# A change to a kernel

A Trainium2 kernel in raw Bass. Each change is traced through the code before it is run; then its result is given, and at the end why.

## The inputs

The reference program's inputs, by name, type and shape:

~~~text
x: float32 [4, 512, 256]
ctx_1024: float32 [4, 512, 256]
fside_BxSxS2_0: float32 [4, 512, 512]
mask_BxS2_ik0: int32 [4, 512]
g_xattn: float32 [2]
g_ffn: float32 [2]
L0_xattn_WQ_w: float32 [256, 256]
L0_xattn_WQ_b: float32 [256]
L0_xattn_WK_w: float32 [256, 256]
L0_xattn_WK_b: float32 [256]
L0_xattn_WV_w: float32 [256, 256]
L0_xattn_WV_b: float32 [256]
L0_xattn_WO_w: float32 [256, 256]
L0_xattn_WO_b: float32 [256]
L0_ffn_w_q: float32 [256, 512]
L0_ffn_w_k: float32 [256, 512]
L0_ffn_w_gate: float32 [256, 64]
L0_ffn_value_experts: float32 [8, 8, 256, 64]
L0_ffn_output_experts: float32 [8, 8, 64, 256]
L1_xattn_ln_gamma: float32 [256]
L1_xattn_ln_beta: float32 [256]
L1_xattn_w_q: float32 [256, 1024]
L1_xattn_w_kv: float32 [256, 2048]
L1_xattn_w_out: float32 [1024, 256]
L1_xattn_b_out: float32 [256]
L1_xattn_gate: float32 [1]
L1_ffn_w_q: float32 [2048, 256]
L1_ffn_keys: float32 [8, 64, 2, 128]
L1_ffn_expert_down: float32 [4096, 256]
L1_ffn_expert_up: float32 [4096, 256]
L1_ffn_norm_w: float32 [256]
~~~

## The kernel

This version passes the check below. Parts that the changes do not touch are left out, as marked.

~~~python
from contextlib import ExitStack
import numpy as np
import concourse.bass as bass
from concourse import mybir
F32 = mybir.dt.float32
BF16 = mybir.dt.bfloat16
I32 = mybir.dt.int32
U32 = mybir.dt.uint32
ALU = mybir.AluOpType
ACT = mybir.ActivationFunctionType
AX = mybir.AxisListType
P = 128
B, S, D = 4, 512, 256
QT = S // P
# ... lines 15 to 20 left out
        self.sem = ctx.enter_context(nc.semaphore(name))
# ... lines 22 to 49 left out
        g, qt, j, _ = self.unit(u)
# ... lines 51 to 63 left out
EHI, ELO = 128, 32
def build(nc, a, out):
    with ExitStack() as ctx:
        def sb(name, shape, dt=F32):
            return ctx.enter_context(nc.sbuf_tensor(name, shape, dt))
        def sem(name):
            return ctx.enter_context(nc.semaphore(name))
        banks = ctx.enter_context(nc.psum_tensor("banks", [P, 8, 512], F32))
# ... lines 72 to 75 left out
        m["ident"] = sb("ident", [P, P])
# ... lines 77 to 84 left out
        s = {n: sem(n) for n in ("x_loaded", "identity_made", "wb_loaded",
# ... lines 86 to 89 left out
        m["A.dve_took"] = sem("A_dve_took")
# ... lines 91 to 104 left out
    at = [0]
    region = m[key]
    def take(*shape):
        n = int(np.prod(shape))
        v = region[:, at[0]:at[0] + n]
        at[0] += n
        if len(shape) == 2:
            v = v.rearrange("p (a b) -> p a b", b=shape[1])
        elif len(shape) == 3:
            v = v.rearrange("p (a b c) -> p a b c", b=shape[1], c=shape[2])
        return v
# ... lines 116 to 154 left out
    def __init__(self, nc, ctx, m, name, take, second=None, tiles=QT, xstage=None, staged_used=None, kept=1):
# ... lines 156 to 191 left out
        half, base = self.tiles // 2, 2 * self.tiles
# ... lines 193 to 228 left out
def c_attention(nc, a, m):
    A = C_
    s, v = m["s"], weight_views(m)
    banks, ident, x = m["banks"], m["ident"], m["x"]
# ... lines 233 to 237 left out
    take = carve(m)
    DK, T, PAIR = A.dk, A.tiles, 2
    NS, ON = 4, 12
    STEPS = T * QT
# ... lines 242 to 245 left out
    prob = take(NS * PAIR, S)
    onorm = take(ON, S)
    y, bo = take(2, D), take(D)
    low, rowsum, rinv = take(NS, PAIR), take(NS, PAIR), take(NS, PAIR)
    CW, HALF = 512, P // 2
    with ExitStack() as ctx:
# ... lines 252 to 258 left out
        p_ready, rinv_ready, normed = sig("probs_ready", 2 * STEPS), sig("rinv_ready", STEPS), sig("probs_normalised", STEPS)
        t_made = sig("probs_transposed", 2 * STEPS)
        pt0_ready, pt1_ready = sig("pT_first_ready", STEPS), sig("pT_second_ready", STEPS)
        av_made, on_ready = sig("av_made", T), sig("onorm_ready", T)
# ... lines 263 to 272 left out
        with nc.Block() as block:
# ... lines 274 to 297 left out
            def _(eng):
# ... lines 299 to 345 left out
                def scores(b, t, u, n, i):
# ... lines 347 to 349 left out
                    if n + i >= 2:
                        eng.wait_ge(p_ready.sem, p_ready.at(0, 2 * (n + i - 1)))
# ... lines 352 to 371 left out
                def weigh(b, t):
# ... lines 373 to 380 left out
                    last.then_inc(av_made.sem, 1)
# ... lines 382 to 393 left out
                eng.wait_ge(s["identity_made"], 2)
# ... lines 395 to 479 left out
            def _(eng):
                def spread_probs(n, j):
                    if j == 0:
                        eng.wait_ge(low_ready.sem, low_ready.at(0, n + 1))
                        if n >= NS:
                            eng.wait_ge(t_made.sem, t_made.at(0, 2 * (n - NS + 1)))
                            eng.wait_ge(rinv_ready.sem, rinv_ready.at(0, n - NS + 1))
                    eng.activation(prob[:, n % NS * PAIR + j, :], SB[n % 2][:, j, :], ACT.Exp,
                                   bias=low[:, n % NS, j:j + 1], accum_out=rowsum[:, n % NS, j:j + 1]
                                   ).then_inc(p_ready.sem, 1)
                def take_probs(n):
                    eng.wait_ge(t_made.sem, t_made.at(0, 2 * n + 1))
                    tile, qt = divmod(n, QT)
                    if qt == 0 and tile >= 2:
                        eng.wait_ge(av_made.sem, av_made.at(0, tile - 1))
                    eng.activation(pT[:, tile % 2 * PAIR * QT:(tile % 2 + 1) * PAIR * QT, qt * P:qt * P + HALF],
                                   TB[0].rearrange("p (k q) -> p k q", q=HALF), ACT.Copy).then_inc(pt0_ready.sem, 1)
                def take_values(b, c, kt, bank):
                    eng.wait_ge(v_made.sem, v_made.at(b, c * QT + kt + 1))
                    if c == 1:
                        if b:
                            eng.wait_ge(av_made.sem, av_made.at(b - 1, T))
                    elif b:
                        eng.wait_ge(av_made.sem, av_made.at(b - 1, T // 2))
# ... lines 504 to 512 left out
                def take_out(b, t):
                    eng.wait_ge(av_made.sem, av_made.at(b, t + 1))
                    if b >= 1 and t >= 4:
                        eng.wait_ge(out_made.sem, out_made.at(b - 1, QT))
                    eng.activation(onorm[:, (b * T + t) % ON, :], FB[0], ACT.Copy).then_inc(on_ready.sem, 1)
                for b, t, u, n in bursts():
                    if b == B - 1 and (t, u) == (5, 0):
                        stage_tile(eng, m, 0)
                    if b == B - 1 and (t, u) == (T - 1, 0):
                        eng.wait_ge(e.xt_made.sem, e.xt_made.at(0, 1))
                        for c in range(KC):
                            last = eng.activation(e.xnT[0][:, c, :], FB[1][:, c * P:(c + 1) * P], ACT.Copy,
                                                  scale=m["cols"][:, 8 + c:9 + c])
# ... lines 526 to 563 left out
            def _(eng):
# ... lines 565 to 575 left out
                def take_queries(b, t):
# ... lines 577 to 579 left out
                    eng.tensor_scalar(qT[:, t % 2, :], FB[1], DK ** -0.5, None, ALU.mult).then_inc(q_ready.sem, 1)
                def lowest(n):
                    eng.wait_ge(s_made.sem, s_made.at(0, n + 1))
                    if n >= NS:
                        eng.wait_ge(p_ready.sem, p_ready.at(0, 2 * (n - NS + 1)))
                    eng.tensor_reduce(low[:, n % NS, :], SB[n % 2], AX.X, ALU.max, negate=True).then_inc(low_ready.sem, 1)
                def normalise(n):
                    eng.wait_ge(p_ready.sem, p_ready.at(0, 2 * n + 2))
                    eng.reciprocal(rinv[:, n % NS, :], rowsum[:, n % NS, :]).then_inc(rinv_ready.sem, 1)
                    eng.wait_ge(rinv_ready.sem, rinv_ready.at(0, n + 1))
                    for j in range(PAIR):
                        one = prob[:, n % NS * PAIR + j, :]
                        last = eng.tensor_scalar(one, one, rinv[:, n % NS, j:j + 1], None, ALU.mult)
                    last.then_inc(normed.sem, 1)
                def take_probs(n):
                    eng.wait_ge(t_made.sem, t_made.at(0, 2 * n + 2))
                    tile, qt = divmod(n, QT)
                    if qt == 0 and tile >= 2:
                        eng.wait_ge(av_made.sem, av_made.at(0, tile - 1))
# ... lines 599 to 650 left out
def b_attention(nc, a, m):
    A = B_
    s, v = m["s"], weight_views(m)
    banks, ident, x = m["banks"], m["ident"], m["x"]
# ... lines 655 to 659 left out
    take, wide, spare = carve(m), carve(m, "wc"), carve(m, "wab")
    DK, T, PAIR = A.dk, A.tiles, 2
    HALF = P // 2
    NS, NG = 3, 3
    STEPS, VU, GE = T * QT, QT * HB, A.groups * EB
# ... lines 665 to 671 left out
    prob, pT = take(NS * PAIR, S), take(PAIR, QT, S)
    scaled = take(NG, EB * DK)
    low, rowsum, rinv = take(NS, PAIR), take(NS, PAIR), take(NS, PAIR)
# ... lines 675 to 687 left out
    with ExitStack() as ctx:
# ... lines 689 to 698 left out
        p_ready, rinv_ready, normed = sig("probs_ready", STEPS), sig("rinv_ready", STEPS), sig("probs_gated", STEPS)
        t_made, pt0_ready, pt1_ready = sig("probs_transposed", STEPS), sig("pT_first_ready", STEPS), sig("pT_second_ready", STEPS)
        av_made, ot_ready = sig("av_made", T), sig("onT_ready", T)
# ... lines 702 to 712 left out
        with nc.Block() as block:
            @block.sync
            def _(eng):
                g = A_.groups - 1
                eng.wait_ge(m["A.dve_took"], m["A.multiplied"])
# ... lines 718 to 729 left out
            def _(eng):
# ... lines 731 to 738 left out
                for g in range(A.groups):
# ... lines 740 to 743 left out
                    eng.tensor_copy(pickers[:, g * EB:(g + 1) * EB, :].rearrange("p e (j k) -> p e j k", j=2),
                                    ident[:, g * 2 * EB:(g + 1) * 2 * EB].rearrange("p (j e) -> p e j", j=2)
                                    .unsqueeze(3).to_broadcast([P, EB, 2, DK])).then_inc(consts, 1)
# ... lines 747 to 752 left out
            def _(eng):
# ... lines 754 to 811 left out
                def values(b, units):
                    for n in units:
# ... lines 814 to 825 left out
                        for kc in range(KC):
                            last = eng.matmul(value_bank(b, n), xnT[:, kc, t * P:(t + 1) * P],
                                              w_val[:, kc, h * EB * DK:(h + 1) * EB * DK],
                                              start=(kc == 0), stop=(kc == KC - 1))
                        last.then_inc(val_made.sem, 1)
                def scores(b, t, i, qt, n):
# ... lines 832 to 838 left out
                    for j in range(PAIR):
                        r = slice(j * DK, (j + 1) * DK)
# ... lines 841 to 843 left out
                def turn_probs(qt, n):
# ... lines 845 to 848 left out
                    for j in range(PAIR):
                        for kt in range(qt + 1):
                            for half in range(2):
                                r, at = slice(half * HALF, (half + 1) * HALF), (j * (qt + 1) + kt) * HALF
                                last = eng.transpose(TB[half][:, at:at + HALF],
                                                     prob[r, n % NS * PAIR + j, kt * P:(kt + 1) * P], ident[r, r])
                    last.then_inc(t_made.sem, 1)
                def weigh(b, t):
# ... lines 857 to 869 left out
                    for kt in range(QT):
                        for j in range(PAIR):
                            h = t * PAIR + j
                            last = eng.matmul(FB[j * DK:(j + 1) * DK, kt * P:], vtok[:, kt, h * DK:(h + 1) * DK],
                                              pT[:, j, kt, kt * P:], start=(kt == 0), stop=(kt == QT - 1))
                    last.then_inc(av_made.sem, 1)
# ... lines 876 to 955 left out
            def _(eng):
# ... lines 957 to 962 left out
                def squash_gates(b):
# ... lines 964 to 966 left out
                    eng.activation(gates, FB[:, 0:QT * 64].rearrange("p (a e) -> p a e", e=EB), ACT.Exp, scale=-1.0
# ... lines 968 to 973 left out
                def take_queries(b, t):
# ... lines 975 to 977 left out
                    eng.activation(qT[:, t % 2, :], FB, ACT.Copy, scale=-(DK ** -0.5)).then_inc(q_ready.sem, 1)
# ... lines 979 to 985 left out
                def spread_probs(qt, n):
                    L = P * (qt + 1)
                    eng.wait_ge(low_ready.sem, low_ready.at(0, n + 1))
                    if n >= NS:
                        eng.wait_ge(rinv_ready.sem, rinv_ready.at(0, n - NS + 1))
                    for j in range(PAIR):
                        one = prob[:, n % NS * PAIR + j, 0:L]
                        last = eng.activation(one, one, ACT.Exp, bias=low[:, n % NS, j:j + 1], scale=-1.0,
                                              accum_out=rowsum[:, n % NS, j:j + 1])
                    last.then_inc(p_ready.sem, 1)
                def take_probs(qt, n):
                    eng.wait_ge(t_made.sem, t_made.at(0, n + 1))
                    if n >= QT:
                        eng.wait_ge(av_made.sem, av_made.at(0, n // QT))
# ... lines 1000 to 1002 left out
                def take_out(b, t):
                    eng.wait_ge(av_made.sem, av_made.at(b, t + 1))
# ... lines 1005 to 1037 left out
            def _(eng):
                def pick_experts(b):
                    wide_best = best.unsqueeze(2).to_broadcast([P, VU, EB])
                    wide_rev = rev.unsqueeze(1).to_broadcast([P, VU, EB])
# ... lines 1042 to 1047 left out
                    eng.reciprocal(gates, gates).then_inc(pick.sem, 1)
# ... lines 1049 to 1051 left out
                    eng.tensor_tensor(hit, gates, top.unsqueeze(2).to_broadcast([P, VU, EB]), ALU.is_equal
# ... lines 1053 to 1062 left out
                def scale_values(b, n):
# ... lines 1064 to 1069 left out
                    eng.tensor_tensor(scaled[:, n % NG, :].rearrange("p (k e) -> p k e", e=EB),
                                      value_bank(b, n).rearrange("p (k e) -> p k e", e=EB),
                                      gm[:, t * HB + h, :].unsqueeze(1).to_broadcast([P, DK, EB]), ALU.mult
                                      ).then_inc(val_scaled.sem, 1)
                def sum_values(b, n):
                    h, t = VALUES[n]
                    eng.wait_ge(val_scaled.sem, val_scaled.at(b, n + 1))
                    if n == 0 and b:
                        eng.wait_ge(av_made.sem, av_made.at(b - 1, T))
                    eng.tensor_reduce(vtok[:, t, h * DK:(h + 1) * DK],
# ... lines 1080 to 1087 left out
                def lowest(qt, n):
                    L = P * (qt + 1)
                    eng.wait_ge(s_made.sem, s_made.at(0, n + 1))
                    if n >= NS:
                        eng.wait_ge(t_made.sem, t_made.at(0, n - NS + 1))
                        eng.wait_ge(p_ready.sem, p_ready.at(0, n - NS + 1))
                    for j in range(PAIR):
                        last = eng.tensor_tensor_reduce(prob[:, n % NS * PAIR + j, 0:L], SB[j][:, 0:L], cneg[:, S - L:S],
                                                        1.0, 3.0e38, ALU.add, ALU.min, low[:, n % NS, j:j + 1])
                    last.then_inc(low_ready.sem, 1)
                def gate_probs(b, t, qt, n):
                    L = P * (qt + 1)
                    eng.wait_ge(p_ready.sem, p_ready.at(0, n + 1))
                    eng.reciprocal(rinv[:, n % NS, :], rowsum[:, n % NS, :]).then_inc(rinv_ready.sem, 1)
                    eng.wait_ge(rinv_ready.sem, rinv_ready.at(0, n + 1))
                    for j in range(PAIR):
                        one, h = prob[:, n % NS * PAIR + j, 0:L], t * PAIR + j
                        last = eng.tensor_scalar(one, one, rinv[:, n % NS, j:j + 1],
                                                 top_gate[:, b % 2, qt * HB + h:qt * HB + h + 1], ALU.mult, ALU.mult)
                    last.then_inc(normed.sem, 1)
                def take_probs(qt, n):
                    eng.wait_ge(t_made.sem, t_made.at(0, n + 1))
                    if n >= QT:
                        eng.wait_ge(av_made.sem, av_made.at(0, n // QT))
# ... lines 1112 to 1178 left out
def a_attention(nc, a, m):
    A = A_
    s, v = m["s"], weight_views(m)
    banks, ident, x = m["banks"], m["ident"], m["x"]
    SB, TB = [banks[:, j, :] for j in range(4)], banks[:, 4:6, :]
    OB, MB = banks[:, 6, :], banks[:, 7, :]
    wq, wk, wv, wo, bo = (v["A." + w] for w in ("wq", "wk", "wv", "wo", "bo"))
    gate = m["gates"][:, 0:1]
    take, big1, big2, wide = carve(m), carve(m, "big1"), carve(m, "big2"), carve(m, "wc")
    GH, DK, G, STRIP, HALF = A.group, A.dk, A.groups, A.strip, P // 2
    PER = G * QT
    LAST = B * PER
    ctxT, braw = big2(KC, B * S), big2(QT, S)
    vtok = [big1(QT, A.heads, STRIP) for _ in range(2)]
    onorm, whole = m["A.onorm"], [big1(KC, S), m["A.last_whole"]]
    pT = [wide(GH, QT, 2 * P) for _ in range(2)]
    xstage = take(QT, D)
    prob = take(2, GH, S)
    qs, ks = take(G, S), take(G, S)
    qc, kc_ = take(2, S), take(2, S)
    oT = big1(S)
    rows = [big1(2, S), take(2, S)]
    mm, bt = take(S), take(S)
    xnT = big1(KC, S)
# ... lines 1203 to 1209 stand in the diff
    scale = DK ** -0.5
    OUT_AT = (5, 6, 10, 12)
    def slot(n):
        b, i = divmod(n, PER)
        more = b + 1 < B
        if i % QT == 3:
            return ("mult", (n - 7) // QT) if n >= 7 and (n - 7) // QT < B * G else None
# ... lines 1217 to 1221 left out
            return ("out", b - 1, OUT_AT.index(i))
        if more and i in (2, 13):
            return ("k" if i == 2 else "q", b + 1, 0)
        if more and i in (8, 9):
            return ("x", b + 1, i - 8)
        if more and i in (4, 14):
# ... lines 1228 to 1233 stand in the diff
    MADE = {job: n + 1 for n, job in enumerate(JOBS)}
    ON_ACT = ("x", "v")
    TOOK = {}
    for on_act in (True, False):
        for n, job in enumerate(job for job in JOBS if (job[0] in ON_ACT) == on_act):
            TOOK[job] = n + 1
    with ExitStack() as ctx:
        def sem(name):
            return ctx.enter_context(nc.semaphore("A_" + name))
# ... lines 1243 to 1246 left out
        mask_loaded, bias_loaded = sem("mask_loaded"), [sem(f"bias_loaded_{t}") for t in range(QT)]
        stat_step, root_step, staged = sem("stat_step"), sem("root_step"), sem("xn_staged")
        row_step, fold_step, fold_first = sem("row_step"), sem("fold_step"), sem("fold_first_step")
        ones_made = sem("ones_made")
        job_made, act_took, dve_took = sem("job_made"), sem("act_took"), m["A.dve_took"]
        m["A.multiplied"] = TOOK[("mult", B * G - 1)]
# ... lines 1253 to 1259 stand in the diff
            return (act_took if job[0] in ON_ACT else dve_took), TOOK[job]
        def bank_free(eng, job):
            sem_, count = took(JOBS[MADE[job] - 2])
            eng.wait_ge(sem_, count)
        ROWS, FOLD = 5, 4
        def fold_at(b, t):
            return FOLD * (QT * b + t) if b else FOLD * t
        def fold_rows(eng, b):
# ... lines 1268 to 1270 left out
            if b >= 2:
                eng.wait_ge(dve_took, TOOK[("k", b - 2, 1)])
# ... lines 1273 to 1279 left out
            eng.tensor_scalar(rows[b % 2][:, 1, :], mm, scale, -scale, ALU.mult, ALU.add).then_inc(row_step, 1)
            eng.tensor_scalar(mcol, mzero, -1.0, 1.0, ALU.mult, ALU.add).then_inc(row_step, 1)
        def fold_bias(eng, b, t, done, n, keep, scratch):
# ... lines 1283 to 1286 left out
            if b >= 2:
                eng.wait_ge(low_ready, GH * PER * (b - 1))
# ... lines 1289 to 1309 left out
        with nc.Block() as block:
            @block.sync
            def _(eng):
                tokens = a["x"].rearrange("b (t p) d -> p (b t) d", p=P)
                context = a["ctxT"].rearrange("(c p) n -> p c n", p=P)
                def load_mask(b):
                    if b:
                        eng.wait_ge(row_step, ROWS * b)
                    eng.dma_start(mraw, a["mask"][b].rearrange("(a k) -> a k", a=1).to_broadcast([P, S])).then_inc(mask_loaded, 16)
                    eng.dma_start(mcraw, a["mask.cols"][b]).then_inc(mask_loaded, 16)
                def load_bias(b, t):
                    eng.dma_start(braw[:, t, :], a["bias"][b].rearrange("(t p) k -> p t k", p=P)[:, t, :]
                                  ).then_inc(bias_loaded[t], 16)
                def move(whole, spread, job, b, t):
                    eng.wait_ge(dve_took, TOOK[job])
                    if b:
                        eng.wait_ge(s_made, PER * (b - 1) + 2 * QT * (t + 1))
                    for g in (2 * t, 2 * t + 1):
                        for j in range(GH):
                            if b or g:
                                r = (g % 2 * GH + j) * DK
                                eng.dma_start(spread[STRIP * j:STRIP * j + DK, g, :], whole[r:r + DK, t, :]
                                              ).then_inc(strips[g], 16)
                def compact(b, g):
                    eng.wait_ge(dve_took, TOOK[("mult", G * b + g)])
                    if b >= 2:
                        eng.wait_ge(job_made, MADE[("out", b - 2, QT - 1)])
                    for j in range(GH):
                        r = (g % 2 * GH + j) * DK
                        eng.dma_start(whole[b % 2][r:r + DK, g // 2, :], onorm[STRIP * j:STRIP * j + DK, g % 2, :]
                                      ).then_inc(compacted[g], 16)
                eng.dma_start(x[:, 0:QT, :], tokens[:, 0:QT, :]).then_inc(s["x_first_loaded"], 16)
                eng.dma_start(m["gates"][:, 0:5], a["scalars"].rearrange("(a n) -> a n", a=1).to_broadcast([P, 5])
# ... lines 1343 to 1355 left out
                eng.dma_start(bo, a["L0_xattn_WO_b"].rearrange("(a n) -> a n", a=1).to_broadcast([P, D])).then_inc(wo_loaded, 16)
# ... lines 1357 to 1361 left out
                for b in range(B):
# ... lines 1363 to 1371 left out
                    if b:
                        compact(b - 1, G - 1)
# ... lines 1374 to 1383 left out
            def _(eng):
                def stage_x(b):
                    eng.wait_ge(root_step, ROOT * (b + 1))
                    eng.wait_ge(s["x_loaded"], 16)
                    eng.wait_ge(job_made, MADE[("x", b - 1, 1)])
# ... lines 1389 to 1398 left out
                    for t in range(QT):
                        xt = x[:, b * QT + t, :]
                        eng.tensor_tensor(xt, xt, shift, ALU.add).then_inc(shifted, 1)
                eng.memset(ident[:, :], 0.0).then_inc(s["identity_made"], 1)
                eng.wait_ge(s["identity_made"], 1)
                eng.affine_select(out=ident[:, :], in_=ident[:, :], compare_op=ALU.not_equal, fill=1.0,
# ... lines 1405 to 1410 stand in the diff
                fold_rows(eng, 1)
                for b in range(1, B):
                    find_root(eng, b)
                    stage_x(b)
                    if b == 1:
                        shift_x(0)
# ... lines 1417 to 1424 left out
            def _(eng):
                def keys_first():
                    eng.wait_ge(wk_loaded, 16)
                    eng.wait_ge(ctx_first, 16)
                    for kc in range(KC):
                        for j in range(GH):
                            last = eng.matmul(SB[0][STRIP * j:STRIP * (j + 1), :], wk[:, kc, DK * j:DK * j + STRIP],
                                              ctxT[:, kc, 0:S], start=(kc == 0), stop=(kc == KC - 1))
                    last.then_inc(job_made, 1)
                def queries_first():
                    eng.wait_ge(wq_loaded, 16)
                    eng.wait_ge(act_took, TOOK[("x", 0, 1)])
                    for kc in range(KC):
                        for j in range(GH):
                            last = eng.matmul(SB[3][STRIP * j:STRIP * (j + 1), :], wq[:, kc, DK * j:DK * j + STRIP],
                                              xnT[:, kc, :], start=(kc == 0), stop=(kc == KC - 1))
                    last.then_inc(job_made, 1)
                def turn_x(b, c, bank):
                    eng.wait_ge(staged, QT if b == 0 else QT + b)
                    if b:
                        eng.wait_ge(job_made, MADE[("q", b - 1, 1)])
                        bank_free(eng, ("x", b, c))
                    for t in range(QT):
                        last = eng.transpose(bank[:, t * P:(t + 1) * P], xstage[:, t, c * P:(c + 1) * P], ident[:, :])
                    last.then_inc(job_made, 1)
                def queries(b, t, bank):
                    if bank is MB and b + t:
                        bank_free(eng, ("q", b, t))
                    eng.wait_ge(act_took, TOOK[("x", b, 1)])
# ... lines 1454 to 1456 left out
                    last.then_inc(job_made, 1)
                def keys(b, t, bank):
                    if bank is MB:
# ... lines 1460 to 1465 left out
                    last.then_inc(job_made, 1)
                def values(b, c, bank):
                    if bank is MB:
# ... lines 1469 to 1476 left out
                    last.then_inc(job_made, 1)
                def constant():
                    bank_free(eng, ("const",))
                    eng.wait_ge(cols_loaded, 16)
                    eng.wait_ge(wo_loaded, 32)
                    for kc in range(KC):
# ... lines 1483 to 1497 stand in the diff
                        for g in range(G):
                            eng.wait_ge(compacted[g], 16 * GH * (b + 1))
                    for kc in range(KC):
                        last = eng.matmul(bank[:, 0:D], whole[b % 2][:, kc, t * P:(t + 1) * P], wo[:, kc, :],
                                          start=(kc == 0), stop=(kc == KC - 1))
                    last.then_inc(job_made, 1)
                def keep_busy(bank, times):
                    for _ in range(times):
                        eng.matmul(bank, ident[:, :], m["wab"][:, 0:512], start=True, stop=True)
                def scores(n):
                    b, i = divmod(n, PER)
                    g, qt = divmod(i, QT)
                    if n == 0:
                        eng.wait_ge(dve_took, TOOK[("qg",)])
                    elif qt == 0:
                        eng.wait_ge(strips[g], strips_at(b, g))
                    if n:
                        eng.wait_ge(low_ready, GH * n)
                    for j in range(GH):
                        r = slice(STRIP * j, STRIP * j + DK)
                        last = eng.matmul(SB[j], qs[r, g, qt * P:(qt + 1) * P], ks[r, g, :], start=True, stop=True)
                    last.then_inc(s_made, 1)
                def turn_probs(n, pair):
                    eng.wait_ge(p_ready, GH * n + 2 * pair + 2)
# ... lines 1522 to 1526 left out
                    for j in range(2):
                        for kt in range(QT):
                            for half in range(2):
                                r, at = slice(half * HALF, (half + 1) * HALF), (j * QT + kt) * HALF
                                last = eng.transpose(TB[:, half, at:at + HALF],
                                                     prob[r, n % 2, 2 * pair + j, kt * P:(kt + 1) * P], ident[r, r])
                    last.then_inc(t_made, 1)
                def weigh(p, part):
                    b, g = divmod(p // 2, G)
                    if part == 0:
                        eng.wait_ge(pt_act, 2 * p + 2)
                        eng.wait_ge(pt_dve, 2 * p + 2)
                        if p % 2 == 0 and p:
                            eng.wait_ge(o_taken, p // 2)
                    eng.wait_ge(act_took, TOOK[("v", b, part)])
                    if p == 0:
                        eng.wait_ge(ones_made, 2)
                    for kt in (2 * part, 2 * part + 1):
                        for j in range(GH):
                            last = eng.matmul(OB[STRIP * j:STRIP * (j + 1), p % 2 * 2 * P:(p % 2 + 1) * 2 * P],
                                              vtok[b % 2][:, kt, g * GH + j, :], pT[p % 2][:, j, kt, :],
                                              start=(kt == 0), stop=(kt == QT - 1))
                    last.then_inc(av_made, 1)
                eng.wait_ge(s["identity_made"], 2)
# ... lines 1551 to 1557 left out
                keys(0, 0, OB)
                queries(0, 0, MB)
                for n in range(LAST + 4):
                    b, i = divmod(n, PER)
                    if 1 <= n < LAST:
                        scores(n)
# ... lines 1564 to 1570 stand in the diff
                        keys(b, 1, MB)
                    if i == 2 and b + 1 < B:
                        keys(b + 1, 0, MB)
                    if i == 4 and b + 1 < B:
                        values(b + 1, 0, MB)
                    if n == 5:
                        constant()
                    if i in OUT_AT and 0 < b < B:
                        outputs(b - 1, OUT_AT.index(i), MB)
                    if i in (8, 9) and b + 1 < B:
                        turn_x(b + 1, i - 8, MB)
                    if i == 13 and b + 1 < B:
                        queries(b + 1, 0, MB)
                    if i == 14 and b + 1 < B:
                        values(b + 1, 1, MB)
                    if 5 < n <= LAST and slot(n) is None:
                        sem_, count = took([slot(k) for k in range(n) if slot(k) is not None][-1])
                        eng.wait_ge(sem_, count)
                        keep_busy(MB, 1)
                    if 1 <= n <= LAST:
                        turn_probs(n - 1, 1)
                    if n >= 3 and (n - 3) // 2 < LAST // 2:
                        weigh((n - 3) // 2, (n - 3) % 2)
                    if n > LAST:
                        eng.wait_ge(low_ready, GH * LAST)
                        keep_busy(SB[0], 2)
            @block.scalar
            def _(eng):
                def take_x(b, c, bank):
                    eng.wait_ge(job_made, MADE[("x", b, c)])
                    eng.activation(xnT[:, c, :], bank, ACT.Copy).then_inc(act_took, 1)
                def take_values(b, c, bank):
                    eng.wait_ge(job_made, MADE[("v", b, c)])
                    if b >= 2:
                        eng.wait_ge(av_made, PER * (b - 1))
                    eng.activation(vtok[b % 2][:, 2 * c:2 * c + 2, :, 0:DK],
                                   bank.rearrange("p (t h r) -> p t h r", t=2, r=DK), ACT.Copy).then_inc(act_took, 1)
                def take_pair(n):
                    eng.wait_ge(t_made, 2 * n + 1)
                    if n >= 4 and n % 2 == 0:
                        eng.wait_ge(av_made, n - 2)
                    at = n % 2 * P
                    eng.activation(pT[n // 2 % 2][:, 0:2, :, at:at + P].rearrange("p j k (f q) -> p (j k) f q", f=2),
# ... lines 1614 to 1624 stand in the diff
                        eng.wait_ge(dve_took, TOOK[("mult", g - 1)])
                    eng.activation(oT, OB, ACT.Copy).then_inc(o_taken, 1)
                eng.wait_ge(s["scalars_loaded"], 16)
                eng.activation(m["gates"][:, 0:5], m["gates"][:, 0:5], ACT.Tanh).then_inc(s["scalars_ready"], 1)
                for c in range(KC):
                    take_x(0, c, SB[1 + c])
                for c in range(2):
                    take_values(0, c, TB[:, c, :])
                for n in range(LAST + 4):
                    b, i = divmod(n, PER)
                    if 1 <= n <= LAST:
                        take_pair(n - 1)
                    for j in range(2 if n < LAST else 0):
                        spread_probs(n, j)
                    if i in (8, 9) and b + 1 < B:
                        take_x(b + 1, i - 8, MB)
                    if i in (4, 14) and b + 1 < B:
                        take_values(b + 1, 0 if i == 4 else 1, MB)
                    for j in range(2, GH if n < LAST else 2):
# ... lines 1644 to 1647 left out
            def _(eng):
# ... lines 1649 to 1657 left out
                def take_first(job, out, bank, col, row):
                    eng.wait_ge(job_made, MADE[job])
                    eng.scalar_tensor_tensor(out=out, in0=bank, scalar=m["cols"][:, col:col + 1], in1=rows[0][:, row, :],
                                             op0=ALU.add, op1=ALU.mult).then_inc(dve_took, 1)
                def take_queries(b, t, bank):
                    eng.wait_ge(job_made, MADE[("q", b, t)])
# ... lines 1664 to 1667 left out
                    eng.scalar_tensor_tensor(out=qc[:, t, :], in0=bank, scalar=m["cols"][:, t:t + 1], in1=rows[b % 2][:, 1, :],
                                             op0=ALU.add, op1=ALU.mult).then_inc(dve_took, 1)
                def take_keys(b, t, bank):
                    eng.wait_ge(job_made, MADE[("k", b, t)])
# ... lines 1672 to 1675 left out
                    eng.scalar_tensor_tensor(out=kc_[:, t, :], in0=bank, scalar=m["cols"][:, 2 + t:3 + t], in1=rows[b % 2][:, 0, :],
                                             op0=ALU.add, op1=ALU.mult).then_inc(dve_took, 1)
                def lowest(n, j):
                    b, i = divmod(n, PER)
                    qt = i % QT
                    if j == 0:
                        eng.wait_ge(s_made, n + 1)
                        if n >= 2:
                            eng.wait_ge(t_made, 2 * (n - 2) + 2)
                        if n == 0:
                            eng.wait_ge(fold_first, FOLD)
                        elif i < QT:
# ... lines 1688 to 1704 stand in the diff
                        eng.wait_ge(av_made, n - 2)
                    at = n % 2 * P
                    eng.tensor_copy(pT[n // 2 % 2][:, 2:4, :, at:at + P].rearrange("p j k (f q) -> p (j k) f q", f=2),
                                    TB.rearrange("p f (c q) -> p c f q", q=HALF)).then_inc(pt_dve, 1)
                def add_constant():
                    eng.wait_ge(job_made, MADE[("const",)])
                    eng.wait_ge(wo_loaded, 32)
                    eng.tensor_tensor(shift, MB[:, 0:D], bo, ALU.add).then_inc(dve_took, 1)
                    eng.wait_ge(dve_took, TOOK[("const",)])
                    eng.tensor_scalar(shift, shift, gate, None, ALU.mult).then_inc(shift_step, 2)
                def update(b, t, bank):
                    eng.wait_ge(job_made, MADE[("out", b, t)])
                    eng.wait_ge(shifted, QT * b + t + 1)
                    xt = x[:, b * QT + t, :]
                    eng.scalar_tensor_tensor(out=xt, in0=bank[:, 0:D], scalar=gate, in1=xt, op0=ALU.mult, op1=ALU.add
                                             ).then_inc(dve_took, 1)
# ... lines 1721 to 1732 left out
                eng.wait_ge(cols_loaded, 16)
                eng.wait_ge(row_step, ROWS)
                fold_bias(eng, 0, 0, fold_first, 0, prob[:, 1, 0, :], prob[:, 1, 1, :])
                take_first(("kg",), ks[:, 0, :], SB[0], 11, 0)
                take_first(("qg",), qs[:, 0, :], SB[3], 10, 1)
                for n in range(LAST + 4):
# ... lines 1739 to 1748 stand in the diff
                        take_keys(0, 0, OB)
                        take_queries(0, 0, MB)
                    if i % QT == 3 and n >= 7:
                        normalise((n - 7) // QT)
                    if i == 0 and b < B:
                        take_queries(b, 1, MB)
                    if i == 1 and b < B:
                        take_keys(b, 1, MB)
                    if i == 2 and b + 1 < B:
                        take_keys(b + 1, 0, MB)
                    if n == 5:
                        add_constant()
                    if i in OUT_AT and 0 < b < B:
                        update(b - 1, OUT_AT.index(i), MB)
                    if i == 13 and b + 1 < B:
                        take_queries(b + 1, 0, MB)
# ... lines 1765 to 1770 left out
                    if n >= LAST - 3 and n - LAST + 3 < following.parts:
                        if n == LAST - 3:
                            eng.wait_ge(dve_took, TOOK[("out", 0, QT - 1)])
                            eng.wait_ge(job_made, MADE[("x", B - 1, 1)])
                        following.on_vector(eng, 0, n - LAST + 3)
# ... lines 1776 to 1778 left out
    at = slice(quarter * quart, (quarter + 1) * quart)
    eng.dma_start(m["big1"][:, at], a["D.downT"].rearrange("p a b -> p (a b)")[:, at]
                  ).then_inc(m["s"][f"down_loaded_{quarter}"], 16)
class first_tile:
    def __init__(self, nc, ctx, m):
        def sem(name):
            return ctx.enter_context(nc.semaphore("D_" + name))
# ... lines 1786 to 1792 left out
        self.free = [1792]
# ... lines 1794 to 1804 left out
        last = eng.matmul(bank[:, q * NK:(q + 1) * NK], wq[:, hc, kc * P:(kc + 1) * P], keysT[:, hc, :],
                          start=True, stop=True)
    last.then_inc(m["D"].fold_made, 1)
def stage_tile(eng, m, i):
# ... lines 1809 to 1813 left out
    eng.activation(e.xstage, m["x"][:, i, :], ACT.Identity, scale=e.norm.rstds[b][:, t:t + 1], bias=e.norm.shifts[b][:, t:t + 1]
# ... lines 1815 to 1826 left out
        last = eng.max_index(e.topi[:, hc, :], e.top[:, hc, :], e.sims[:, hc, :])
    last.then_inc(e.step.sem, 1)
def product_key_experts(nc, a, m):
    s = m["s"]
    bank, ident, x = m["bank"], m["ident"], m["x"]
# ... lines 1832 to 1838 left out
    take, wide, spare = carve(m), carve(m, "wc"), carve(m, "wab")
# ... lines 1840 to 1850 left out
    G = [spare(ELO, P), take(ELO, P)]
# ... lines 1852 to 1861 left out
    every_other = ident.rearrange("p (n two) -> p two n", two=2)
    SELECT, PICK = 3, 5
    late, LATE, LATE_FROM = e.norm, 4, 2
    with ExitStack() as ctx:
        def sig(what, per):
            return Signal(nc, ctx, f"D_{what}", per)
        def sem(what):
            return ctx.enter_context(nc.semaphore("D_" + what))
        consts, odd_ready = sem("consts"), sem("odd_ready")
        staged, xt_made, xt_ready, sim_made, sim_ready, step = e.staged, e.xt_made, e.xt_ready, e.sim_made, e.sim_ready, e.step
        STEPS = 43
# ... lines 1873 to 1880 left out
        with nc.Block() as block:
# ... lines 1882 to 1904 left out
            def _(eng):
                def turn_x(i):
                    eng.wait_ge(staged.sem, staged.at(i, 1))
                    for c in range(KC):
                        last = eng.transpose(XP[:, c * P:(c + 1) * P], xstage[:, c * P:(c + 1) * P], ident[:, :])
# ... lines 1910 to 1957 left out
                def spend(i, par, n):
# ... lines 1959 to 1962 left out
                    for j in range(n * NJ, (n + 1) * NJ):
                        last = eng.matmul(UPP[par][:, 0:D], G[par][:, j, :], up[:, j, :],
# ... lines 1965 to 1998 left out
            def _(eng):
                def select(i, par):
                    eng.wait_ge(xt_made.sem, xt_made.at(i, 1))
                    for c in range(KC):
                        last = eng.activation(xnT[par][:, c, :], XP[:, c * P:(c + 1) * P], ACT.Copy,
                                              scale=m["cols"][:, 8 + c:9 + c])
# ... lines 2005 to 2011 left out
                def picks(i):
# ... lines 2013 to 2016 left out
                    eng.activation(keyT, SP[:, 0:2 * NSEL].rearrange("p (f n) -> p f n", n=NSEL).unsqueeze(3)
                                   .to_broadcast([P, 2, NSEL, 2]), ACT.Copy).then_inc(selt_ready.sem, 1)
# ... lines 2019 to 2042 left out
            def _(eng):
# ... lines 2044 to 2049 left out
                def topk(i, part):
# ... lines 2051 to 2062 left out
                    if part == 2:
                        halves = top.rearrange("p (h c) k -> p h c k", c=2)
                        mark(eng.tensor_tensor(pairs.rearrange("p h (a b) -> p h a b", b=TOP),
                                               halves[:, :, 0, :].unsqueeze(3).to_broadcast([P, HD, TOP, TOP]),
                                               halves[:, :, 1, :].unsqueeze(2).to_broadcast([P, HD, TOP, TOP]), ALU.add))
# ... lines 2068 to 2072 left out
                    if part == 3:
# ... lines 2074 to 2082 left out
                        mark(eng.tensor_copy(paf, pa.unsqueeze(2).to_broadcast([P, NSEL, 2])))
                        mark(eng.tensor_copy(pbf, pb.unsqueeze(2).to_broadcast([P, NSEL, 2])))
                    if part == 4:
                        reach()
                        numbers = topf.rearrange("p (h c) k -> p h c k", c=2)
                        for c, place, key in ((0, paf, i1), (1, pbf, i2)):
                            halves = [P, NSEL, TOP // 2, 2]
                            mark(eng.tensor_tensor(eq.rearrange("p n (a two) -> p n a two", two=2),
                                                   place.unsqueeze(2).to_broadcast(halves),
                                                   iota.unsqueeze(1).to_broadcast(halves), ALU.is_equal))
                            reach()
                            e4 = eq.rearrange("p (h k) a -> p h k a", k=TOP)
                            mark(eng.tensor_tensor(e4, e4, numbers[:, :, c, :].unsqueeze(2).to_broadcast([P, HD, TOP, TOP]),
# ... lines 2096 to 2111 left out
                def split_score(i):
                    eng.wait_ge(selt_ready.sem, selt_ready.at(i, 2))
                    for f in range(3):
                        eng.tensor_copy(scT[:, :, f, :], sc.unsqueeze(2).to_broadcast([P, NSEL, 2])).then_inc(split.sem, 1)
# ... lines 2116 to 2119 left out
                def onehots(i, c):
# ... lines 2121 to 2123 left out
                    free = (i, 2 * c - 2) if c >= 2 else (i - 1, 2 * c + 6)
                    if w_made.due(*free):
                        eng.wait_ge(w_made.sem, w_made.at(*free))
# ... lines 2127 to 2221 left out
~~~

## The check

Each version is built for the chip and then run in the instruction-level simulator with its race detector on. The run must end, and the outputs must be finite and agree with the reference within bounds. A version can fail by a data race, a semaphore race, a deadlock, NaN or inf, wrong values, a read of memory that it has not written, or a refusal by the build. The simulator fills memory that was never written with NaN and refuses most reads of bytes that still belong to an earlier tile.

## Change 1, to the kernel above

~~~diff
--- before.py
+++ after.py
@@ -1203,7 +1203,7 @@
     bneg = [big2(QT, S), take(QT, S)]
     mraw, mcraw = big1(S).bitcast(I32), take(QT).bitcast(I32)
     mcol, mzero = take(QT), take(QT)
-    low, rowsum, rinv = take(2, GH), take(2, QT * GH), take(2, QT * GH)
+    low = take(2, GH)
     stats, mv = take(QT, 6), take(QT, 2)
     ve, lnv, rstd, t1, t2 = (take(QT) for _ in range(5))
     shift = take(D)
@@ -1228,6 +1228,7 @@
             return ("v", b + 1, 0 if i == 4 else 1)
         return None
     following = m["B.norm"]
+    sum_rows = v["free"][:, 0:P]
     JOBS = [("kg",), ("x", 0, 0), ("x", 0, 1), ("qg",), ("v", 0, 0), ("v", 0, 1), ("k", 0, 0), ("q", 0, 0)]
     for n in range(LAST + 4):
         JOBS += [slot(n)] if slot(n) is not None else []
@@ -1253,7 +1254,8 @@
         strips = [sem(f"strips_loaded_{g}") for g in range(G)]
         s_made, low_ready, p_ready = sem("scores_made"), sem("low_ready"), sem("probs_ready")
         t_made, pt_act, pt_dve = sem("probs_transposed"), sem("pT_by_scalar"), sem("pT_by_vector")
-        av_made, o_taken, rinv_ready = sem("av_made"), sem("o_taken"), sem("rinv_ready")
+        av_made, o_taken = sem("av_made"), sem("o_taken")
+        inverted = sem("sums_inverted")
         def strips_at(b, g):
             return 128 * (b + 1) if g else 128 * b
         def took(job):
@@ -1405,6 +1407,9 @@
                                   base=0, pattern=[[-1, P]], channel_multiplier=1).then_inc(s["identity_made"], 1)
                 for i in range(2):
                     eng.memset(vtok[i][:, :, :, DK:STRIP], 1.0).then_inc(ones_made, 1)
+                eng.tensor_copy(sum_rows.rearrange("p (j r) -> p j r", r=STRIP),
+                                ident.rearrange("p (j r) -> p j r", r=STRIP)[:, :, DK:DK + 1].to_broadcast([P, GH, STRIP])
+                                ).then_inc(ones_made, 1)
                 fold_rows(eng, 0)
                 for t in range(1, QT):
                     fold_bias(eng, 0, t, fold_step, FOLD * (t - 1), mm, bt)
@@ -1483,15 +1488,12 @@
                         last = eng.matmul(MB[:, 0:D], m["cols"][:, 12 + kc:13 + kc].to_broadcast([P, P]), wo[:, kc, :],
                                           start=(kc == 0), stop=(kc == KC - 1))
                     last.then_inc(job_made, 1)
-                def inverses(g):
-                    eng.wait_ge(rinv_ready, g + 1)
+                def sums(g):
+                    eng.wait_ge(o_taken, g + 1)
                     bank_free(eng, ("mult", g))
-                    for qt in range(QT):
-                        for j in range(GH):
-                            last = eng.matmul(MB[STRIP * j:STRIP * (j + 1), qt * P:(qt + 1) * P],
-                                              rinv[:, g % 2, qt * GH + j:qt * GH + j + 1].to_broadcast([P, STRIP]),
-                                              ident[:, :], start=True, stop=True)
-                    last.then_inc(job_made, 1)
+                    if g == 0:
+                        eng.wait_ge(ones_made, 3)
+                    eng.matmul(MB, sum_rows, oT, start=True, stop=True).then_inc(job_made, 1)
                 def outputs(b, t, bank):
                     bank_free(eng, ("out", b, t))
                     if t == 0:
@@ -1564,7 +1566,7 @@
                     if 1 <= n <= LAST:
                         turn_probs(n - 1, 0)
                     if i % QT == 3 and n >= 7:
-                        inverses((n - 7) // QT)
+                        sums((n - 7) // QT)
                     if i == 0 and b < B:
                         queries(b, 1, MB)
                     if i == 1 and b < B:
@@ -1614,11 +1616,8 @@
                                    TB.rearrange("p f (c q) -> p c f q", q=HALF), ACT.Copy).then_inc(pt_act, 1)
                 def spread_probs(n, j):
                     eng.wait_ge(low_ready, GH * n + j + 1)
-                    if n % QT == 0 and n >= 2 * QT:
-                        eng.wait_ge(rinv_ready, n // QT - 1)
-                    one, at = prob[:, n % 2, j, :], n % QT * GH + j
-                    eng.activation(one, one, ACT.Exp, bias=low[:, n % 2, j:j + 1], scale=-1.0,
-                                   accum_out=rowsum[:, n // QT % 2, at:at + 1]).then_inc(p_ready, 1)
+                    one = prob[:, n % 2, j, :]
+                    eng.activation(one, one, ACT.Exp, bias=low[:, n % 2, j:j + 1], scale=-1.0).then_inc(p_ready, 1)
                 def take_o(g):
                     eng.wait_ge(av_made, 4 * (g + 1))
                     if g:
@@ -1688,17 +1687,14 @@
                             eng.wait_ge(fold_step, fold_at(b, qt))
                     eng.tensor_tensor_reduce(prob[:, n % 2, j, :], SB[j], bneg[b % 2][:, qt, :], 1.0, 3.0e38,
                                              ALU.add, ALU.min, low[:, n % 2, j:j + 1]).then_inc(low_ready, 1)
-                def invert(g):
-                    eng.wait_ge(p_ready, GH * QT * (g + 1))
-                    if g >= 2:
-                        eng.wait_ge(dve_took, TOOK[("mult", g - 2)])
-                    eng.reciprocal(rinv[:, g % 2, :], rowsum[:, g % 2, :]).then_inc(rinv_ready, 1)
                 def normalise(g):
                     eng.wait_ge(job_made, MADE[("mult", g)])
                     eng.wait_ge(o_taken, g + 1)
                     if g >= 2:
                         eng.wait_ge(compacted[(g - 2) % G], 16 * GH * ((g - 2) // G + 1))
-                    eng.tensor_tensor(onorm[:, g % 2, :], MB, oT, ALU.mult).then_inc(dve_took, 1)
+                    eng.reciprocal(onorm[:, g % 2, :], MB).then_inc(inverted, 1)
+                    eng.wait_ge(inverted, g + 1)
+                    eng.tensor_tensor(onorm[:, g % 2, :], onorm[:, g % 2, :], oT, ALU.mult).then_inc(dve_took, 1)
                 def take_pair(n):
                     eng.wait_ge(t_made, 2 * n + 2)
                     if n >= 4 and n % 2 == 0:
@@ -1739,10 +1735,6 @@
                     b, i = divmod(n, PER)
                     for j in range(GH if n < LAST else 0):
                         lowest(n, j)
-                        if j == 1 and i % QT == 0 and n >= QT:
-                            invert(n // QT - 1)
-                    if n == LAST:
-                        invert(B * G - 1)
                     if 1 <= n <= LAST:
                         take_pair(n - 1)
                     if n == 0:
~~~

### Trace

1. Hunks in order.
 - `low, rowsum, rinv` becomes `low = take(2, GH)`: the `take` region gives back 64 fp32 per partition, and later slices move down.
 - `sum_rows = v["free"][:, 0:P]`: a new view, 128 fp32 wide.
 - Semaphore `rinv_ready` goes, `inverted` arrives.
 - Pool: a `tensor_copy` from `ident` into `sum_rows`, third increment of `ones_made`.
 - PE: `inverses` (16 matmuls from `rinv`) becomes `sums` (one matmul, `sum_rows` by `oT`, into MB), with waits on `o_taken` and `ones_made` 3. The call is renamed.
 - ACT: `spread_probs` loses `accum_out` and the `rinv_ready` wait.
 - DVE: `invert` is removed with its waits on `p_ready` and `dve_took`. `normalise` does a reciprocal MB -> `onorm`, waits on `inverted`, then multiplies in place by `oT`. The two `invert` calls in the loop go.

2. Arithmetic. GH = 4 strips on 128 partitions give STRIP 32. `r = (g % 2 * GH + j) * DK` with two groups per 128 rows gives DK 16. `vtok[i][:, :, :, DK:STRIP]` is 1.0, so OB rows 32j+16 to 32j+31 hold the sum of the unnormalised probabilities of head j. `sum_rows[p, 32j+r] = ident[p, 32j+16]`, which is 1 only at p = 32j+16. The matmul gives MB[32j+r, q] = oT[32j+16, q], the sum for head j. Its reciprocal times `oT` is the normalised output. The exponential and the PV product use the same probabilities as before, so the values agree.

3. Operands. MB is bank 7, 512 fp32, so one matmul of 512 columns fits. `sum_rows` is 128 by 128, `oT` 128 by 512, both SBUF. The reciprocal has one PSUM input and writes SBUF on DVE, which is legal. The multiply now has two SBUF inputs, both starting at partition 0. The Pool copy has SBUF on both sides: source [P, 4, 1] broadcast to [P, 4, 32], destination viewed as [P, 4, 32]. `ident.rearrange` on `m["ident"]` is also used by `every_other`. Nothing here is refused.

4. Can `sums` deadlock PE? For g = 0, n = 7: `weigh` has run for n = 3 to 6, p = 0 and 1, two parts each, so `av_made` reaches 4. `take_o(0)` needs 4. ACT at n = 7 runs `take_pair(6)`, which needs `t_made` 13, and `turn_probs(6, 0)` is issued just before `sums(0)`. `spread_probs(7, j)` needs `low_ready` 29 to 32. DVE's `lowest(7, j)` needs `s_made` 8 and `t_made` 12, both already issued. The call of `take_o` is among lines left out. If it stands at n = 7 or earlier, PE gets `o_taken` 1. A call after the spreads of n = 8 would already have stopped the old DVE in `normalise(0)`, since those spreads need `lowest(8)`. Middle trip g = 1, n = 11: `av_made` 8 came at n = 10, and `take_o(1)` needs `mult` 0, issued by DVE at n = 7. Last g = 15, n = 67: `weigh` ended at n = 66 with p = 31, and the loop runs to 67. No cycle shows.

5. Does anyone overwrite `oT` while `sums(g)` reads it? `take_o(g+1)` waits on `TOOK[("mult", g)]`. That increment is on the multiply, behind `job_made` at `MADE[("mult", g)]`, behind the matmul. Ordered. MB: `dve_took` rises on the multiply, after `eng.wait_ge(inverted, g + 1)`, so the reciprocal's read of bank 7 has finished when `bank_free` passes for the next job.

6. `onorm[:, g % 2, :]` is now written twice. The first write stands behind the wait on `compacted[(g - 2) % G]`, so compaction of g-2 is over. The in-place multiply waits for `inverted` g+1, incremented once per g by one engine. `compact` waits for the multiply. Closed.

7. Removed waits. The wait on `rinv_ready` in `spread_probs` guarded only `rowsum` reuse. `p_ready` in `invert` guarded the sums read. `prob` and `low` reuse rests on `eng.wait_ge(t_made, 2 * (n - 2) + 2)`: that transpose count follows p_ready for all four heads of n-2. Still guarded.

8. `ones_made` now has three increments, all from Pool instructions. `weigh` at p = 0 waits for 2 and `sums(0)` for 3. One engine supplies them in queue order, as `job_made` and `dve_took` do for intermediate counts. The value 3 includes the copy, so PE's read of `sum_rows` is behind its write.

9. Is the Pool copy behind the writer of what it reads? The stream reads: `eng.memset(ident[:, :], 0.0).then_inc(s["identity_made"], 1)`, then `eng.wait_ge(s["identity_made"], 1)`, then `eng.affine_select(out=ident...)` incrementing to 2, then two `vtok` memsets, then `eng.tensor_copy(sum_rows..., ident...)`. Between `affine_select` and the copy there is no wait at all: neither memset waits, and the copy does not wait for `identity_made` 2. The only wait passed is the value 1, met by the memset of `ident`. So the copy reads `ident` after a write whose completion nothing on Pool before it awaits.

10. Could queue order close that? The Trainium skill's GPSIMD page says that completion gates only what waits on the semaphore and does not hold back the next Pool instruction; the stale read it measured is across cores. Here each core reads the 16 partitions it wrote, with two memsets between, so the chip might well return right data. The check, however, needs an ordering edge. The kernel itself places one between memset and `affine_select` on the same partitions, and DVE does likewise in `normalise` and `add_constant`. The two memsets touch `vtok` and carry no wait. The edge is absent.

11. `v["free"]` is defined in lines left out, so its overlap with weight loads or `wab` cannot be judged. The `take` region shrank, so space is no concern.

12. Weighing: the algebra, PE/ACT/DVE handshakes, banks and counts hold. The unordered read of `ident` by the Pool copy against `affine_select` is present on every schedule and comes at the start of the kernel. The forecast is that the race detector reports it. The remaining doubt is whether the detector takes Pool's queue order as enough for a same-partition read.

Verdict before the run: it fails with a data race (chance of passing: 32 in 100).

### Result

The version failed with a data race.

~~~text
RaceCondition: Single-core race (core 0)
READ(ident) without proper synchronization with prior op WRITE(ident) which is Pool instruction #7, but this READ is only synchronized with Pool instructions through #5.
Prior Instruction I-339 :  PL TensorScalarAffineSelect out=[dt.float32@ident_set:[[128, 128], [1, 128]]] in=[R[Pool_val_1065353216_340], dt.float32@ident_set:[[128, 128], [1, 128]]] base=0 pattern=[[-1, 128]] channel_multiplier=1 compare_op=AluOpType.not_equal fill_value=nan  update:S[identity_made]++1
Current Instruction I-344 :  PL TensorCopy out=[dt.float32@wab_set+2304:[[5248, 128], [1, 128]]] in=[dt.float32@ident_set+16:[[128, 128], [32, 4], [0, 32]]]  update:S[A_ones_made]++1
~~~

## Trying a fix

Step 9 found it: I-344 is the added `tensor_copy`, reading `ident`; I-339, Pool #7, is `affine_select`, and the read is synchronized only through #5. The repair supplies a wait for `identity_made` 2, placed directly before the copy so neither `vtok` memset is held back.

~~~diff
--- before.py
+++ after.py
@@ -1408,4 +1408,5 @@
                 for i in range(2):
                     eng.memset(vtok[i][:, :, :, DK:STRIP], 1.0).then_inc(ones_made, 1)
+                eng.wait_ge(s["identity_made"], 2)
                 eng.tensor_copy(sum_rows.rearrange("p (j r) -> p j r", r=STRIP),
                                 ident.rearrange("p (j r) -> p j r", r=STRIP)[:, :, DK:DK + 1].to_broadcast([P, GH, STRIP])
~~~

The count 2 is reached by the memset and `affine_select`, both issued earlier on Pool, so the copy gains its edge and cannot deadlock. No count or space total changes. The handshakes of `sums` and `normalise` close on printed lines. What remains is the unprinted extent of `v["free"]`, which the message places at `wab_set+2304`: another user of those bytes would show only now. That risk looks small. Chance of passing: 85 in 100.

The patched version passed the check.

The patched version passed, so the completion order was what the check lacked; it was not run on a chip. The patch supplies that order with a real wait and keeps the whole change, giving up only overlap of the copy, and of Pool work queued behind it, with `affine_select`. A wait before the `vtok` memsets would do too. The forecast's "close on printed lines" is false for `sums` and `normalise`, which both wait for `o_taken`: the call of `take_o` is left out.

## Why change 1 failed

The deciding rule, as the message shows it: a Pool read does not count as synchronised with an earlier Pool write of the same bytes through its place in the queue; it needs a wait or a drain. In the Pool section of `a_attention` before the change, the printed reader of `ident` is the affine select itself, and it stands behind the wait for 1; PE passes `eng.wait_ge(s["identity_made"], 2)` before it reads `ident`.

On a chip (not run) both instructions start at partition 0, so each Q7 core reads the 16 partitions it wrote. By the Trainium skill's GPSIMD page, a core starts the next instruction after its share of the last, and the stale read measured there is across cores. That points to the checker alone objecting.

The trace in hindsight. The forecast was right. Steps 9 and 10 decided it, and both hold: step 9 found no wait between `affine_select` and the copy, and step 10 said that the check needs an ordering edge.

Step 4 rested on the left-out call of `take_o`, and step 11 on the left-out definition of `v["free"]`. The message places `sum_rows` at `wab_set+2304`. The patched version keeps that view, the `sums` handshake and the three increments of `ones_made`, which settles those doubts for the simulator only. The doubt in step 12, whether Pool's queue order is enough for a same-partition read, is settled: for this checker it is not.

To carry over. When a change adds a Pool instruction that reads a buffer written earlier on Pool in the same `nc.Block()`, find the last writer and check that a wait which covers that writer, not only an earlier instruction, or a drain stands between the two; by the message, this checker does not accept the queue alone as ordering such a read after the write.
